# A change to a kernel

A Trainium2 kernel in Tile for eight cores. Each change is traced through the code before it is run; then its result is given, and at the end why.

## The inputs

From the reference program:

~~~python
kernel_name = 'mk_adj_resnorm_d2_adj_r2_dfb6c8'
~~~

The reference program's inputs, by name, type and shape, before any split over the cores:

~~~text
x: bfloat16 [128, 64, 384]
adj: bfloat16 [128, 64, 64]
L0_gnn_wq: bfloat16 [384, 384]
L0_gnn_bq: bfloat16 [384]
L0_gnn_wk: bfloat16 [384, 384]
L0_gnn_bk: bfloat16 [384]
L0_gnn_wv: bfloat16 [384, 384]
L0_gnn_bv: bfloat16 [384]
L0_gnn_wo: bfloat16 [384, 384]
L0_gnn_bo: bfloat16 [384]
L0_gnn_w1: bfloat16 [384, 1536]
L0_gnn_b1: bfloat16 [1536]
L0_gnn_w2: bfloat16 [1536, 384]
L0_gnn_b2: bfloat16 [384]
L0_gnn_alpha1: bfloat16 [384]
L0_gnn_gamma1: bfloat16 [384]
L0_gnn_alpha2: bfloat16 [384]
L0_gnn_gamma2: bfloat16 [384]
L1_gnn_Wl: bfloat16 [2, 384, 384]
L1_gnn_bl: bfloat16 [2, 384]
L1_gnn_Ws: bfloat16 [2, 384, 384]
L1_gnn_bs: bfloat16 [2, 384]
L1_gnn_Wr: bfloat16 [2, 384, 384]
L1_gnn_br: bfloat16 [2, 384]
L1_gnn_ln_w: bfloat16 [2, 384]
L1_gnn_ln_b: bfloat16 [2, 384]
~~~

## The kernel

This version passes the check below. Lines that stand in the diff are not repeated here, as marked.

~~~python
import concourse.tile as tile
import concourse.bass as bass
from concourse import mybir
from concourse.kernels.custom_comms.mesh import tile_mesh_allgather_device
BF = mybir.dt.bfloat16
F32 = mybir.dt.float32
ACTF = mybir.ActivationFunctionType
ALU = mybir.AluOpType
AX = mybir.AxisListType
D = 384
NP = 4
# ... lines 12 to 17 stand in the diff
    shape[axis] = n
    return a.to_broadcast(shape)
def kernel(tc: tile.TileContext, ins: dict, outs: list) -> None:
    nc = tc.nc
    out = outs[0].rearrange("b n d -> (b n) d")
    x = ins["x"].rearrange("b n d -> (b n) d")
    adj = ins["adj"]
    V, S, G, T = nc.vector, nc.scalar, nc.gpsimd, nc.tensor
    SC_ATT = 48 ** -0.5
    SC_GNN = 384 ** -0.5
    group = [list(range(8))]
# ... lines 29 to 36 stand in the diff
        nc.sync.dma_start(out=x_sb[:, 0:2, :], in_=xr[:, 0:2, :])
        nc.sync.dma_start(out=x_sb[:, 2:4, :], in_=xr[:, 2:4, :])
        def wload(nm, src, eng, kt=3, raw=False):
            if raw:
                t = wk.tile([128, kt, src.shape[1]], BF, name=nm, tag="raw", bufs=6)
            else:
                t = cst.tile([128, kt, src.shape[1]], BF, name=nm)
            eng.dma_start(out=t[:], in_=src.rearrange("(k p) d -> p k d", p=128))
            return t
        rows = cst.tile([32, 128], BF, name="rows")
        V.memset(rows[:], 0.0)
        wq_d = wload("wq_d", ins["L0_gnn_wq"], nc.scalar, raw=True)
        wk_d = wload("wk_d", ins["L0_gnn_wk"], nc.scalar, raw=True)
        for k, nm in enumerate(("L0_gnn_bq", "L0_gnn_bk", "L0_gnn_bv")):
            nc.scalar.dma_start(
                out=rows[4 * k:4 * k + 4].rearrange("p (h c) -> p h c", h=2)[:, :, 0:48],
                in_=ins[nm].rearrange("(p h c) -> p h c", h=2, c=48),
            )
        for nm, r0, n in (("L0_gnn_b1", 12, 12), ("L0_gnn_alpha1", 24, 3), ("L0_gnn_gamma1", 27, 3)):
            nc.scalar.dma_start(out=rows[r0:r0 + n], in_=ins[nm].rearrange("(r c) -> r c", c=128))
        adjA = cst.tile([128, NP, 2, 64], BF, name="adjA")
        adjr = adj.rearrange("(q s) i j -> s i q j", s=2)
        for s in range(2):
            nc.sync.dma_start(out=adjA[s * 64:(s + 1) * 64].rearrange("p a g j -> p (a g) j"), in_=adjr[s])
        wv_d = wload("wv_d", ins["L0_gnn_wv"], nc.sync)
        wo_p = cst.tile([128, 4, D], BF, name="wo_p")
        V.memset(wo_p[:], 0.0)
        wor = ins["L0_gnn_wo"].rearrange("(p h c) d -> h c p d", h=2, c=48)
        for hh in range(2):
            nc.sync.dma_start(out=wo_p[hh * 64:hh * 64 + 48], in_=wor[hh])
        rows2 = cst.tile([6, 128], BF, name="rows2")
        nc.scalar.dma_start(out=rows2[0:3], in_=ins["L1_gnn_ln_w"][0].rearrange("(r c) -> r c", c=128))
        nc.scalar.dma_start(out=rows2[3:6], in_=ins["L1_gnn_ln_b"][0].rearrange("(r c) -> r c", c=128))
        def brow(nm, src):
            t = cst.tile([128, D], BF, name=nm)
            nc.sync.dma_start(out=t[:], in_=(src if isinstance(src, bass.AP) else src[:]).partition_broadcast(128))
            return t
        bo_r = brow("bo_r", ins["L0_gnn_bo"])
        nc.sync.dma_start(out=x_sb[:, 4:8, :], in_=xr[:, 4:8, :])
        al1_r = brow("al1_r", ins["L0_gnn_alpha1"])
        ga1_r = brow("ga1_r", ins["L0_gnn_gamma1"])
        b2_r = brow("b2_r", ins["L0_gnn_b2"])
        w1 = wload("w1", ins["L0_gnn_w1"], nc.sync)
        wg_raw = []
        for l in range(2):
            for c in ("Wl", "Ws", "Wr"):
                wg_raw.append(wload(f"raw{c}{l}", ins[f"L1_gnn_{c}"][l], nc.sync, raw=True))
        w2 = wload("w2", ins["L0_gnn_w2"], nc.sync, kt=12)
        al2_r = brow("al2_r", ins["L0_gnn_alpha2"])
        ga2_r = brow("ga2_r", ins["L0_gnn_gamma2"])
        blr = cst.tile([128, 2, D], BF, name="blr")
        bs_row = cst.tile([1, 2, D], BF, name="bs_row")
        for l in range(2):
            nc.sync.dma_start(out=blr[0:64, l, :], in_=ins["L1_gnn_bl"][l].partition_broadcast(64))
            nc.sync.dma_start(out=blr[64:128, l, :], in_=ins["L1_gnn_br"][l].partition_broadcast(64))
        nc.sync.dma_start(out=bs_row[:], in_=ins["L1_gnn_bs"][:].unsqueeze(0))
        lnw_r = brow("lnw_r", ins["L1_gnn_ln_w"][1])
        lnb_r = brow("lnb_r", ins["L1_gnn_ln_b"][1])
        ident = cst.tile([128, 128], BF, name="ident")
        G.memset(ident[:], 0.0)
        G.affine_select(out=ident[:], in_=ident[:], compare_op=ALU.not_equal, fill=1.0, base=0,
                        pattern=[[-1, 128]], channel_multiplier=1)
        neghalf = cst.tile([128, 8], F32, name="neghalf")
        V.memset(neghalf[:], -0.5)
        ones = cst.tile([1, 128], BF, name="ones")
        V.memset(ones[:], 1.0)
        wq_p = cst.tile([128, 3, 8, 64], BF, name="wq_p")
        wk_p = cst.tile([128, 3, 8, 64], BF, name="wk_p")
        V.memset(wq_p[:, :, :, 48:64], 0.0)
        V.memset(wk_p[:, :, :, 48:64], 0.0)
        vbd = [cst.tile([128, 16, 2, 64], BF, name=f"vbd{i}") for i in range(2)]
        for t in vbd:
            V.memset(t[:], 0.0)
        V.tensor_copy(out=wq_p[:, :, :, 0:48], in_=wq_d[:].rearrange("p k (h c) -> p k h c", c=48))
        V.tensor_copy(out=wk_p[:, :, :, 0:48], in_=wk_d[:].rearrange("p k (h c) -> p k h c", c=48))
        pv_ps = P1([128, 38], BF, "pv_ps")
        T.transpose(pv_ps[:, 0:32], rows[:], ident[0:32, 0:32])
        T.transpose(pv_ps[:, 32:38], rows2[:], ident[0:6, 0:6])
        pv = cst.tile([128, 38], F32, name="pv")
        V.tensor_copy(out=pv[:], in_=pv_ps[:])
        bqs = cst.tile([128, 4], F32, name="bqs")
        V.tensor_scalar(out=bqs[:], in0=pv[:, 0:4], scalar1=SC_ATT, scalar2=None, op0=ALU.mult)
        bvT = cst.tile([128, 4], BF, name="bvT")
        V.tensor_copy(out=bvT[:], in_=pv[:, 8:12])
        BQ, BK, B1, AL1, GA1, LW, LB = 0, 4, 12, 24, 27, 32, 35
        ca_ps = P1([128, D], F32, "ca_ps")
        for hp in range(4):
            T.matmul(ca_ps[:], lhsT=bvT[:, hp:hp + 1].to_broadcast([128, 128]), rhs=wo_p[:, hp, :],
                     start=hp == 0, stop=hp == 3)
        c_att = cst.tile([128, D], BF, name="c_att")
        V.tensor_tensor(out=c_att[:], in0=ca_ps[:], in1=bo_r[:], op=ALU.add)
        gb_r = cst.tile([128, D], BF, name="gb_r")
        G.tensor_tensor(out=gb_r[:], in0=ga1_r[:], in1=b2_r[:], op=ALU.add)
        def pow_rstd(v, n, nm):
            r = wk.tile([128, n], F32, name=nm + "r")
            G.tensor_tensor(out=r[:], in0=v[:], in1=neghalf[:, 0:n], op=ALU.pow)
            return r
        def rstd_of(var_ap, n, mulc, eps, nm):
            v = wk.tile([128, n], F32, name=nm + "v")
            V.tensor_scalar(out=v[:], in0=var_ap, scalar1=mulc, scalar2=eps, op0=ALU.mult, op1=ALU.add)
# ... lines 137 to 152 stand in the diff
                    qp = P1([128, 512], F32, "qk_ps")
                    for k in range(3):
                        T.matmul(qp[:], lhsT=W[:, k, 2 * m:2 * m + 2, :].rearrange("p h c -> p (h c)"), rhs=xT[:, k, :],
                                 start=k == 0, stop=k == 2)
                    if eng == 0:
# ... lines 158 to 291 stand in the diff
            r2s = []
# ... lines 293 to 299 stand in the diff
                V.tensor_tensor(out=r2[:], in0=f2[:], in1=x1b[:, t], op=ALU.add)
# ... lines 301 to 306 stand in the diff
            for g in range(2):
                t = pr * 2 + g
                xg = wk.tile([128, D], BF, name="xg", tag="p384", bufs=8)
                G.tensor_tensor(out=xg[:], in0=x_sb[:, t], in1=ga2_r[:], op=ALU.add)
                y = wk.tile([128, D], BF, name="y", tag="v384", bufs=16)
                V.scalar_tensor_tensor(out=y[:], in0=r2s[g][:], scalar=rs[:, g:g + 1], in1=al2_r[:], op0=ALU.mult, op1=ALU.mult)
                y2 = wk.tile([128, D], BF, name="y2", tag="v384", bufs=16)
                V.tensor_tensor(out=y2[:], in0=y[:], in1=xg[:], op=ALU.add)
                st = wk.tile([128, 6], F32, name="st", bufs=4)
                V.bn_stats(out=st[:], in_=y2[:])
# ... lines 317 to 327 stand in the diff
        outr = out.rearrange("(r t p) d -> t p r d", r=8, p=128)
# ... lines 329 to 335 stand in the diff
                        tk = g * 128 + s * 64
                        T.matmul(up[s * 64:(s + 1) * 64, g, :], lhsT=h[:, k, tk:tk + 64], rhs=h[:, k, tk:tk + 64],
                                 start=k == 0 and g == 0, stop=k == 2, skip_group_check=True)
            nm = wk.tile([128, 2], F32, name="nm")
            V.tensor_reduce(out=nm[:], in_=up[:], axis=AX.X, op=ALU.max)
            nms = wk.tile([128, 2], F32, name="nms")
            V.tensor_scalar(out=nms[:], in0=nm[:], scalar1=-SC_GNN, scalar2=None, op0=ALU.mult)
            e = wk.tile([128, 2, 64], BF, name="e")
            z = wk.tile([128, 2], F32, name="z")
# ... lines 345 to 376 stand in the diff
                        for ci, W in enumerate((Wl, Wr)):
# ... lines 378 to 390 stand in the diff
                             start=False, stop=True, skip_group_check=True)
                st = wk.tile([128, 6], F32, name="stg", bufs=4)
                V.bn_stats(out=st[:], in_=cx[:])
                V.bn_aggr(out=mv[:, g, :], in_=st[:])
                cs.append(cx)
            vv = wk.tile([128, 2], F32, name="vv")
            V.scalar_tensor_tensor(out=vv[:], in0=den2[:], scalar=1e-12, in1=mv[:, :, 1], op0=ALU.mult, op1=ALU.add)
            rl = pow_rstd(vv, 2, "rlg")
            nmr = wk.tile([128, 2], F32, name="nmr")
            V.scalar_tensor_tensor(out=nmr[:], in0=mv[:, :, 0], scalar=-1.0, in1=rl[:], op0=ALU.mult, op1=ALU.mult)
            ns = []
            for g in range(2):
# ... lines 403 to 410 stand in the diff
                for k in range(3):
                    S.activation(out=hT[1][pr][:, k, :], in_=np_[:, k, :], func=ACTF.Relu,
                                 scale=pv[:, LW + k:LW + k + 1], bias=pv[:, LB + k:LB + k + 1])
                return
            E = V if pr == NP - 1 else G
            mf = wk.tile([128, 2, 2], F32, name="mvf")
            ys = []
            for g in range(2):
                t = pr * 2 + g
                q1 = wk.tile([128, D], BF, name="q1", tag="p384", bufs=8)
                E.tensor_tensor(out=q1[:], in0=ns[g][:], in1=lnw_r[:], op=ALU.mult)
                q2 = wk.tile([128, D], BF, name="q2", tag="p384", bufs=8)
                E.tensor_tensor(out=q2[:], in0=q1[:], in1=lnb_r[:], op=ALU.add)
                y = wk.tile([128, D], BF, name="yf", tag="v384", bufs=16)
                V.scalar_tensor_tensor(out=y[:], in0=q2[:], scalar=0.0, in1=h0[:, t], op0=ALU.max, op1=ALU.add)
                st = wk.tile([128, 6], F32, name="stf", bufs=4)
                V.bn_stats(out=st[:], in_=y[:])
                V.bn_aggr(out=mf[:, g, :], in_=st[:])
                ys.append(y)
            rf = rstd_of(mf[:, :, 1], 2, 1.0, 1e-5, "rlf")
            fin = wk.tile([128, 2, D], BF, name="fin", bufs=2)
            fall = wk.tile([128, 2, 8, D], BF, name="fall", tag="big", bufs=2)
            for g in range(2):
                V.tensor_scalar(out=fin[:, g], in0=ys[g][:], scalar1=mf[:, g, 0:1], scalar2=rf[:, g:g + 1],
                                op0=ALU.subtract, op1=ALU.mult)
# ... lines 436 to 450 stand in the diff
~~~

## The check

Each version is built for the chip and then run in the instruction-level simulator with its race detector on. The run must end, and the outputs must be finite and agree with the reference within bounds. A version can fail by a data race, a semaphore race, a deadlock, NaN or inf, wrong values, a read of memory that it has not written, or a refusal by the build. The simulator fills memory that was never written with NaN and refuses most reads of bytes that still belong to an earlier tile. Tile gives a tile its slot at its first write; tiles of one tag take their slots in the order in which the code first writes them, while other ready work may be reordered; a deadlock over slots is found when the kernel is built. The race detector takes semaphore waits and drains, with what follows from them, as order. Queue order serves between TensorE's matmuls and transposes, except in the row-tile case below; on another engine it does not order a compute instruction's write after an earlier compute instruction's read, whatever the distance. It also counts as data races, when nothing orders them, two engines on one PSUM bank and 32-partition quadrant, reads included; two matmuls from different row tiles of one tiling mode into one bank and quadrant; and two Pool instructions in which different Q7 cores both read or both write the same 16 partitions, the cores being counted from each operand's start partition. A wait on an engine's compute instruction covers its earlier compute instructions. Most reads of SBUF or PSUM bytes last written under another tensor's name are refused, padding included.

## Change 1, to the kernel above

~~~diff
--- before.py
+++ after.py
@@ -12,6 +12,13 @@
 SHARD = ("core_a", "core_b", "hbm")
 def input_shard_spec():
     return {"x": (SHARD, None, None), "adj": (SHARD, None, None)}
+SCHED = """
+q0*10 a0 a1 q1*4 a0 q1*2 a0 q1*2 a0 q1*2 a1 a2 a1 w*2 a1 a0 w*2 m
+a2 a3 a2 a1 w*2 a2 w*2 f0*3 a2 f0*2 a3 f0*2 a3 f0*2 a3 f0*3 y0 a3 y0 y1 f1*4 y0 y1 f1*4 y1 f1*4
+w*10 g00 y2 g01 g00*2 y2 g00 y3 g01*2 g00 y2 g01 g00 y3 g02 g01 y3
+g10 g02*2 g01 g03 g02 g10*2 g11 g02 g10 g03*2 g02 g10 g11*2 g03 g11 g12 g03 g10 g11 g03 g12*2 g13 g11 g12 g13*2 g12 g13 g12 g13 g13
+g00 g01 g02 g03 g10 g11 g12 g13 m
+"""
 def bc(ap, axis, n):
     a = ap.unsqueeze(axis)
     shape = list(a.shape)
@@ -29,8 +36,9 @@
     with tc.sbuf_pool(name="cst", bufs=1) as cst, tc.sbuf_pool(name="act", bufs=1) as act, tc.sbuf_pool(
         name="wk", bufs=2
     ) as wk, tc.psum_pool(name="ps", bufs=1) as ps:
-        def P1(shape, dt, nm):
-            return ps.tile(shape, dt, tag="bank", bufs=8, name=nm)
+        TAGS = {"m": 3, "s": 2, "t": 1, "o": 2}
+        def P1(shape, dt, nm, tag="m"):
+            return ps.tile(shape, dt, tag=tag, bufs=TAGS[tag], name=nm)
         NOSYNC = mybir.DependencyInfo(mybir.DependencyClass.NoSync, mybir.DependencyReason.DATA)
         x_sb = act.tile([128, 8, D], BF, name="x_sb")
         xr = x.rearrange("(t p) d -> p t d", p=128)
@@ -137,16 +145,20 @@
             return pow_rstd(v, n, nm)
         x1T = [act.tile([128, 3, 512], BF, name=f"x1T{c}") for c in range(2)]
         x1b = act.tile([128, 8, D], BF, name="x1b")
-        last_exp = None
-        for c in range(2):
+        st8 = {}
+        xTs, QKs = {}, {}
+        def qkv(c):
             xT = wk.tile([128, 3, 512], BF, name="xT", bufs=2)
+            xTs[c] = xT
             for p in range(2):
                 xp = P1([128, 3, 256], BF, "xT_ps")
                 for g in range(2):
                     for k in range(3):
                         T.transpose(xp[:, k, g * 128:(g + 1) * 128], x_sb[:, c * 4 + p * 2 + g, k * 128:(k + 1) * 128], ident[:])
                 V.tensor_copy(out=xT[:, :, p * 256:(p + 1) * 256], in_=xp[:])
+                yield
             QK = wk.tile([128, 2, 4, 512], BF, name="QK", tag="big", bufs=2)
+            QKs[c] = QK
             QT, KT = QK[:, 0], QK[:, 1]
             for m in range(4):
                 for (W, O, eng) in ((wq_p, QT, 0), (wk_p, KT, 1)):
@@ -158,134 +170,151 @@
                         S.activation(out=O[:, m, :], in_=qp[:], func=ACTF.Identity, bias=bqs[:, m:m + 1], scale=SC_ATT)
                     else:
                         V.tensor_scalar(out=O[:, m, :], in0=qp[:], scalar1=pv[:, BK + m:BK + m + 1], scalar2=None, op0=ALU.add)
-            for pp in range(2):
-                pr = c * 2 + pp
-                t0 = pp * 256
-                vb = vbd[pr % 2]
-                for g in range(2):
-                    vp = P1([128, 384], F32, "v_ps")
+                    yield
+        def attn(pr):
+            c, pp = pr // 2, pr % 2
+            t0 = pp * 256
+            vb = vbd[pr % 2]
+            for g in range(2):
+                vp = P1([128, 384], F32, "v_ps")
+                for s in range(2):
+                    tk = t0 + g * 128 + s * 64
+                    for k in range(3):
+                        for hh in range(2):
+                            T.matmul(
+                                vp[hh * 64:(hh + 1) * 64, s * 192:(s + 1) * 192],
+                                lhsT=xTs[c][:, k, tk:tk + 64],
+                                rhs=wv_d[:, k, :].rearrange("p (a h c) -> p a h c", h=2, c=48)[:, :, hh, :],
+                                start=k == 0, stop=k == 2)
+                for hh in range(2):
+                    S.copy(out=vb[hh * 64:(hh + 1) * 64, g * 8:(g + 1) * 8, hh, 0:48],
+                           in_=vp[hh * 64:(hh + 1) * 64].rearrange("p (a c) -> p a c", c=48))
+            sp = [P1([128, 8, 64], F32, f"s_ps{hh}", "s") for hh in range(2)]
+            for hh in range(2):
+                T.matmul(sp[hh][:].rearrange("p (g h) j -> p g h j", g=2), lhsT=ident[:], rhs=bc(adjA[:, pr], 2, 4),
+                         start=True, stop=False, skip_group_check=True)
+            for g in range(2):
+                for hp in range(4):
                     for s in range(2):
                         tk = t0 + g * 128 + s * 64
-                        for k in range(3):
-                            for hh in range(2):
-                                T.matmul(
-                                    vp[hh * 64:(hh + 1) * 64, s * 192:(s + 1) * 192],
-                                    lhsT=xT[:, k, tk:tk + 64],
-                                    rhs=wv_d[:, k, :].rearrange("p (a h c) -> p a h c", h=2, c=48)[:, :, hh, :],
-                                    start=k == 0, stop=k == 2)
-                    for hh in range(2):
-                        S.copy(out=vb[hh * 64:(hh + 1) * 64, g * 8:(g + 1) * 8, hh, 0:48],
-                               in_=vp[hh * 64:(hh + 1) * 64].rearrange("p (a c) -> p a c", c=48))
-                sp = [P1([128, 8, 64], F32, f"s_ps{hh}") for hh in range(2)]
-                for hh in range(2):
-                    T.matmul(sp[hh][:].rearrange("p (g h) j -> p g h j", g=2), lhsT=ident[:], rhs=bc(adjA[:, pr], 2, 4),
-                             start=True, stop=False, skip_group_check=True)
+                        for hh in range(2):
+                            T.matmul(
+                                sp[hh][s * 64:(s + 1) * 64, g * 4 + hp, :],
+                                lhsT=QKs[c][:, 0][hh * 64:hh * 64 + 48, hp, tk:tk + 64],
+                                rhs=QKs[c][:, 1][hh * 64:hh * 64 + 48, hp, tk:tk + 64],
+                                start=False, stop=True, skip_group_check=True)
+            mx = wk.tile([128, 2, 8], F32, name="mx")
+            ee = wk.tile([128, 8, 2, 64], BF, name="ee")
+            su = wk.tile([128, 16], F32, name="su")
+            for hh in range(2):
+                V.tensor_reduce(out=mx[:, hh, :], in_=sp[hh][:], axis=AX.X, op=ALU.max, negate=True)
+                for a in range(8):
+                    st8["exp"] = S.activation(out=ee[:, a, hh, :], in_=sp[hh][:, a, :], func=ACTF.Exp,
+                                              bias=mx[:, hh, a:a + 1])
+            V.tensor_reduce(out=su[:], in_=ee[:].rearrange("p a h j -> p (a h) j"), axis=AX.X, op=ALU.add)
+            rc = wk.tile([128, 16], BF, name="rc")
+            with nc.allow_low_precision("bf16 softmax weights"):
+                V.reciprocal(out=rc[:], in_=su[:])
+            Pm = wk.tile([128, 16, 64], BF, name="Pm")
+            V.tensor_tensor(out=Pm[:], in0=ee[:].rearrange("p a h j -> p (a h) j"), in1=bc(rc[:], 2, 64), op=ALU.mult)
+            yield
+            ptp = P1([128, 8, 128], BF, "pt_ps", "t")
+            for a in range(8):
+                T.transpose(ptp[:, a, :], Pm[:, 2 * a:2 * a + 2].rearrange("p h j -> p (h j)"), ident[:])
+            PT = wk.tile([128, 8, 128], BF, name="PT")
+            V.tensor_copy(out=PT[:], in_=ptp[:])
+            yield
+            ssq = wk.tile([128, 2], F32, name="ssq")
+            cTs = []
+            r1s = []
+            for g in range(2):
+                t = pr * 2 + g
+                cp = P1([128, 4, 128], F32, "c_ps", "o")
+                for hp in range(4):
+                    for s in range(2):
+                        T.matmul(cp[:, hp, s * 64:(s + 1) * 64], lhsT=vb[:, g * 8 + s * 4 + hp].rearrange("p h c -> p (h c)"),
+                                 rhs=PT[:, g * 4 + hp, s * 64:(s + 1) * 64], start=True, stop=True)
+                cT = wk.tile([128, 4, 128], BF, name="cT", bufs=4)
+                S.copy(out=cT[:], in_=cp[:])
+                cTs.append(cT)
+            yield
+            for g in range(2):
+                t = pr * 2 + g
+                cT = cTs[g]
+                xc = wk.tile([128, D], BF, name="xc", tag="p384", bufs=8)
+                G.tensor_tensor(out=xc[:], in0=x_sb[:, t], in1=c_att[:], op=ALU.add)
+                op_ = P1([128, D], F32, "o_ps", "o")
+                for hp in range(4):
+                    T.matmul(op_[:], lhsT=cT[:, hp, :], rhs=wo_p[:, hp, :], start=hp == 0, stop=hp == 3)
+                r1 = wk.tile([128, D], BF, name="r1", tag="v384", bufs=16)
+                V.tensor_tensor(out=r1[:], in0=op_[:], in1=xc[:], op=ALU.add)
+                jk = wk.tile([128, D], BF, name="jk", tag="jk", bufs=1)
+                S.activation(out=jk[:], in_=r1[:], func=ACTF.Square, accum_out=ssq[:, g:g + 1])
+                r1s.append(r1)
+            rs = rstd_of(ssq[:], 2, 1.0 / D, 1e-6, "rs1")
+            xns = []
+            for g in range(2):
+                xn = wk.tile([128, D], BF, name="xn", tag="v384", bufs=16)
+                V.tensor_scalar(out=xn[:], in0=r1s[g][:], scalar1=rs[:, g:g + 1], scalar2=None, op0=ALU.mult)
+                xns.append(xn)
+            yield
+            xnp = P1([128, 3, 256], BF, "xn_ps", "t")
+            for g in range(2):
+                t = pr * 2 + g
+                xn = xns[g]
+                for k in range(3):
+                    T.transpose(xnp[:, k, g * 128:(g + 1) * 128], xn[:, k * 128:(k + 1) * 128], ident[:])
+                xa = wk.tile([128, D], BF, name="xa", tag="p384", bufs=8)
+                G.tensor_tensor(out=xa[:], in0=xn[:], in1=al1_r[:], op=ALU.mult)
+                G.tensor_tensor(out=x1b[:, t], in0=xa[:], in1=gb_r[:], op=ALU.add)
+            for k in range(3):
+                V.tensor_scalar(out=x1T[c][:, k, t0:t0 + 256], in0=xnp[:, k, :], scalar1=pv[:, AL1 + k:AL1 + k + 1],
+                                scalar2=pv[:, GA1 + k:GA1 + k + 1], op0=ALU.mult, op1=ALU.add)
+        def masks():
+            m2 = cst.tile([128, 64], BF, name="m2")
+            m3 = cst.tile([128, 64], BF, name="m3")
+            id64 = cst.tile([128, 64], BF, name="id64")
+            G.memset(m2[:], 1.0)
+            G.memset(m3[:], 1.0)
+            G.affine_select(out=m2[:], in_=m2[:], compare_op=ALU.is_gt, fill=0.0, base=0, pattern=[[-1, 64]], channel_multiplier=1)
+            G.affine_select(out=m3[:], in_=m3[:], compare_op=ALU.is_gt, fill=0.0, base=64, pattern=[[1, 64]], channel_multiplier=-1)
+            V.tensor_copy(out=m2[64:128], in_=m3[64:128])
+            V.tensor_copy(out=id64[0:64], in_=ident[0:64, 0:64])
+            V.tensor_copy(out=id64[64:128], in_=ident[64:128, 64:128])
+            adjUL = cst.tile([128, NP * 2 * 2, 64], BF, name="adjUL")
+            adjD = cst.tile([128, NP * 2, 64], BF, name="adjD")
+            aT_ps = P1([128, NP, 2, 128], BF, "aT_ps")
+            for p in range(NP):
                 for g in range(2):
-                    for hp in range(4):
-                        for s in range(2):
-                            tk = t0 + g * 128 + s * 64
-                            for hh in range(2):
-                                T.matmul(
-                                    sp[hh][s * 64:(s + 1) * 64, g * 4 + hp, :],
-                                    lhsT=QT[hh * 64:hh * 64 + 48, hp, tk:tk + 64],
-                                    rhs=KT[hh * 64:hh * 64 + 48, hp, tk:tk + 64],
-                                    start=False, stop=True, skip_group_check=True)
-                mx = wk.tile([128, 2, 8], F32, name="mx")
-                ee = wk.tile([128, 8, 2, 64], BF, name="ee")
-                su = wk.tile([128, 8, 2], F32, name="su")
-                for hh in range(2):
-                    V.tensor_reduce(out=mx[:, hh, :], in_=sp[hh][:], axis=AX.X, op=ALU.max, negate=True)
-                    for a in range(8):
-                        last_exp = S.activation(out=ee[:, a, hh, :], in_=sp[hh][:, a, :], func=ACTF.Exp,
-                                                bias=mx[:, hh, a:a + 1], accum_out=su[:, a, hh:hh + 1])
-                rc = wk.tile([128, 16], BF, name="rc")
-                with nc.allow_low_precision("bf16 softmax weights"):
-                    V.reciprocal(out=rc[:], in_=su[:].rearrange("p a h -> p (a h)"))
-                Pm = wk.tile([128, 16, 64], BF, name="Pm")
-                V.tensor_tensor(out=Pm[:], in0=ee[:].rearrange("p a h j -> p (a h) j"), in1=bc(rc[:], 2, 64), op=ALU.mult)
-                ptp = P1([128, 8, 128], BF, "pt_ps")
-                for a in range(8):
-                    T.transpose(ptp[:, a, :], Pm[:, 2 * a:2 * a + 2].rearrange("p h j -> p (h j)"), ident[:])
-                PT = wk.tile([128, 8, 128], BF, name="PT")
-                V.tensor_copy(out=PT[:], in_=ptp[:])
-                ssq = wk.tile([128, 2], F32, name="ssq")
-                r1s = []
-                for g in range(2):
-                    t = pr * 2 + g
-                    cp = P1([128, 4, 128], F32, "c_ps")
-                    for hp in range(4):
-                        for s in range(2):
-                            T.matmul(cp[:, hp, s * 64:(s + 1) * 64], lhsT=vb[:, g * 8 + s * 4 + hp].rearrange("p h c -> p (h c)"),
-                                     rhs=PT[:, g * 4 + hp, s * 64:(s + 1) * 64], start=True, stop=True)
-                    cT = wk.tile([128, 4, 128], BF, name="cT", bufs=4)
-                    S.copy(out=cT[:], in_=cp[:])
-                    xc = wk.tile([128, D], BF, name="xc", tag="p384", bufs=8)
-                    G.tensor_tensor(out=xc[:], in0=x_sb[:, t], in1=c_att[:], op=ALU.add)
-                    op_ = P1([128, D], F32, "o_ps")
-                    for hp in range(4):
-                        T.matmul(op_[:], lhsT=cT[:, hp, :], rhs=wo_p[:, hp, :], start=hp == 0, stop=hp == 3)
-                    r1 = wk.tile([128, D], BF, name="r1", tag="v384", bufs=16)
-                    V.tensor_tensor(out=r1[:], in0=op_[:], in1=xc[:], op=ALU.add)
-                    jk = wk.tile([128, D], BF, name="jk", tag="jk", bufs=1)
-                    S.activation(out=jk[:], in_=r1[:], func=ACTF.Square, accum_out=ssq[:, g:g + 1])
-                    r1s.append(r1)
-                rs = rstd_of(ssq[:], 2, 1.0 / D, 1e-6, "rs1")
-                xnp = P1([128, 3, 256], BF, "xn_ps")
-                for g in range(2):
-                    t = pr * 2 + g
-                    xn = wk.tile([128, D], BF, name="xn", tag="v384", bufs=16)
-                    V.tensor_scalar(out=xn[:], in0=r1s[g][:], scalar1=rs[:, g:g + 1], scalar2=None, op0=ALU.mult)
-                    for k in range(3):
-                        T.transpose(xnp[:, k, g * 128:(g + 1) * 128], xn[:, k * 128:(k + 1) * 128], ident[:])
-                    xa = wk.tile([128, D], BF, name="xa", tag="p384", bufs=8)
-                    G.tensor_tensor(out=xa[:], in0=xn[:], in1=al1_r[:], op=ALU.mult)
-                    G.tensor_tensor(out=x1b[:, t], in0=xa[:], in1=gb_r[:], op=ALU.add)
-                for k in range(3):
-                    V.tensor_scalar(out=x1T[c][:, k, t0:t0 + 256], in0=xnp[:, k, :], scalar1=pv[:, AL1 + k:AL1 + k + 1],
-                                    scalar2=pv[:, GA1 + k:GA1 + k + 1], op0=ALU.mult, op1=ALU.add)
-        m2 = cst.tile([128, 64], BF, name="m2")
-        m3 = cst.tile([128, 64], BF, name="m3")
-        id64 = cst.tile([128, 64], BF, name="id64")
-        G.memset(m2[:], 1.0)
-        G.memset(m3[:], 1.0)
-        G.affine_select(out=m2[:], in_=m2[:], compare_op=ALU.is_gt, fill=0.0, base=0, pattern=[[-1, 64]], channel_multiplier=1)
-        G.affine_select(out=m3[:], in_=m3[:], compare_op=ALU.is_gt, fill=0.0, base=64, pattern=[[1, 64]], channel_multiplier=-1)
-        V.tensor_copy(out=m2[64:128], in_=m3[64:128])
-        V.tensor_copy(out=id64[0:64], in_=ident[0:64, 0:64])
-        V.tensor_copy(out=id64[64:128], in_=ident[64:128, 64:128])
-        adjUL = cst.tile([128, NP * 2 * 2, 64], BF, name="adjUL")
-        adjD = cst.tile([128, NP * 2, 64], BF, name="adjD")
-        aT_ps = P1([128, NP, 2, 128], BF, "aT_ps")
-        for p in range(NP):
-            for g in range(2):
-                for c in range(2):
-                    T.transpose(aT_ps[c * 64:(c + 1) * 64, p, g, :], adjA[:, p, g, :], ident[:])
-        V.tensor_tensor(out=adjUL[:], in0=aT_ps[:].rearrange("p a g (s i) -> p (a g s) i", s=2), in1=bc(m2[:], 1, 16), op=ALU.mult)
-        G.tensor_tensor(out=adjD[:], in0=adjA[:].rearrange("p a g j -> p (a g) j"), in1=bc(id64[:], 1, 8), op=ALU.mult)
-        wT = []
-        for i in range(6):
-            w = cst.tile([128, 3, D], BF, name=f"wT{i}")
-            for k in range(3):
-                wp = P1([128, 3, 128], BF, "w_ps")
-                for o in range(3):
-                    T.transpose(wp[:, o, :], wg_raw[i][:, o, k * 128:(k + 1) * 128], ident[:])
-                (S.copy if k == 0 else V.tensor_copy)(out=w[:, k, :], in_=wp[:].rearrange("p a b -> p (a b)"))
-            wT.append(w)
+                    for c in range(2):
+                        T.transpose(aT_ps[c * 64:(c + 1) * 64, p, g, :], adjA[:, p, g, :], ident[:])
+            V.tensor_tensor(out=adjUL[:], in0=aT_ps[:].rearrange("p a g (s i) -> p (a g s) i", s=2), in1=bc(m2[:], 1, 16), op=ALU.mult)
+            G.tensor_tensor(out=adjD[:], in0=adjA[:].rearrange("p a g j -> p (a g) j"), in1=bc(id64[:], 1, 8), op=ALU.mult)
+            mk.update(adjUL=adjUL, adjD=adjD)
+            yield
+        mk = {}
+        wT = [cst.tile([128, 3, D], BF, name=f"wT{i}") for i in range(6)]
+        def gw():
+            for i in range(6):
+                for k in range(3):
+                    wp = P1([128, 3, 128], BF, "w_ps")
+                    for o in range(3):
+                        T.transpose(wp[:, o, :], wg_raw[i][:, o, k * 128:(k + 1) * 128], ident[:])
+                    (S.copy if k == 0 else V.tensor_copy)(out=wT[i][:, k, :], in_=wp[:].rearrange("p a b -> p (a b)"))
+                    yield
         h0 = act.tile([128, 8, D], BF, name="h0")
         hT = [[wk.tile([128, 3, 256], BF, name=f"hT{l}_{p}", tag="hT", bufs=8) for p in range(NP)] for l in range(2)]
-        fTs = []
-        last_silu = None
-        for c in range(2):
+        fTs = {}
+        def ff1(c):
             fT = wk.tile([128, 12, 512], BF, name="fT", tag="big", bufs=2)
-            fTs.append(fT)
+            fTs[c] = fT
             for m in range(12):
                 fp = P1([128, 512], F32, "f_ps")
                 for k in range(3):
-                    mi = T.matmul(fp[:], lhsT=w1[:, k, m * 128:(m + 1) * 128], rhs=x1T[c][:, k, :], start=k == 0, stop=k == 2)
-                    if k == 0:
-                        tc.add_manual_dep(mi.ins, last_exp.ins.name, NOSYNC, reason="psum slots")
-                last_silu = S.activation(out=fT[:, m, :], in_=fp[:], func=ACTF.Silu, bias=pv[:, B1 + m:B1 + m + 1])
-                tc.add_manual_dep(last_silu.ins, last_exp.ins.name, NOSYNC, reason="act table order")
+                    T.matmul(fp[:], lhsT=w1[:, k, m * 128:(m + 1) * 128], rhs=x1T[c][:, k, :], start=k == 0, stop=k == 2)
+                st8["silu"] = S.activation(out=fT[:, m, :], in_=fp[:], func=ACTF.Silu, bias=pv[:, B1 + m:B1 + m + 1])
+                tc.add_manual_dep(st8["silu"].ins, st8["exp"].ins.name, NOSYNC, reason="act table order")
+                yield
         def ff2(pr):
             fT = fTs[pr // 2]
             ssq2 = wk.tile([128, 2], F32, name="ssq2")
@@ -293,7 +322,7 @@
             for g in range(2):
                 t = pr * 2 + g
                 tk = (pr % 2) * 256 + g * 128
-                f2 = P1([128, D], F32, "f2_ps")
+                f2 = P1([128, D], F32, "f2_ps", "o")
                 for m in range(12):
                     T.matmul(f2[:], lhsT=fT[:, m, tk:tk + 128], rhs=w2[:, m, :], start=m == 0, stop=m == 11)
                 r2 = wk.tile([128, D], BF, name="r2", tag="v384", bufs=16)
@@ -301,6 +330,8 @@
                 jk = wk.tile([128, D], BF, name="jk2", tag="jk", bufs=1)
                 S.activation(out=jk[:], in_=r2[:], func=ACTF.Square, accum_out=ssq2[:, g:g + 1])
                 r2s.append(r2)
+                if g == 0:
+                    yield
             rs = rstd_of(ssq2[:], 2, 1.0 / D, 1e-6, "rs2")
             mv = wk.tile([128, 2, 2], F32, name="mv")
             ys = []
@@ -317,11 +348,14 @@
                 V.bn_aggr(out=mv[:, g, :], in_=st[:])
                 ys.append(y2)
             rl = rstd_of(mv[:, :, 1], 2, 1.0, 1e-5, "rl")
-            hp_ = P1([128, 3, 256], BF, "h_ps")
             for g in range(2):
                 t = pr * 2 + g
                 V.tensor_scalar(out=h0[:, t], in0=ys[g][:], scalar1=mv[:, g, 0:1], scalar2=rl[:, g:g + 1],
                                 op0=ALU.subtract, op1=ALU.mult)
+            yield
+            hp_ = P1([128, 3, 256], BF, "h_ps", "t")
+            for g in range(2):
+                t = pr * 2 + g
                 for k in range(3):
                     T.transpose(hp_[:, k, g * 128:(g + 1) * 128], h0[:, t, k * 128:(k + 1) * 128], ident[:])
             V.tensor_copy(out=hT[0][pr][:], in_=hp_[:])
@@ -329,7 +363,7 @@
         def gnn(l, pr):
             Wl, Ws, Wr = wT[l * 3:(l + 1) * 3]
             h = hT[l][pr]
-            up = P1([128, 2, 64], F32, "u_ps")
+            up = P1([128, 2, 64], F32, "u_ps", "s")
             for k in range(3):
                 for g in range(2):
                     for s in range(2):
@@ -345,32 +379,13 @@
             for g in range(2):
                 ei = S.activation(out=e[:, g, :], in_=up[:, g, :], func=ACTF.Exp, bias=nms[:, g:g + 1], scale=SC_GNN,
                                   accum_out=z[:, g:g + 1])
-                tc.add_manual_dep(ei.ins, last_silu.ins.name, NOSYNC, reason="act table order")
-            ep = P1([128, 2, 128], BF, "e_ps")
-            for g in range(2):
-                for c in range(2):
-                    T.transpose(ep[c * 64:(c + 1) * 64, g, :], e[:, g, :], ident[:])
-            UL = wk.tile([128, 2, 128], BF, name="UL")
-            V.tensor_tensor(out=UL[:], in0=ep[:],
-                            in1=adjUL[:, pr * 4:pr * 4 + 4, :].rearrange("p (g s) i -> p g (s i)", g=2), op=ALU.mult)
-            dl = wk.tile([128, 64], BF, name="dl", bufs=1)
-            sd = wk.tile([128, 2], F32, name="sd")
-            dg = wk.tile([128, 2], F32, name="dg")
-            for g in range(2):
-                V.scalar_tensor_tensor(out=dl[:], in0=e[:, g, :], scalar=1.0, in1=adjD[:, pr * 2 + g, :],
-                                       op0=ALU.mult, op1=ALU.mult, accum_out=dg[:, g:g + 1])
-            for g in range(2):
-                V.scalar_tensor_tensor(out=dl[:], in0=e[:, g, :], scalar=1.0, in1=adjA[:, pr, g, :],
-                                       op0=ALU.mult, op1=ALU.mult, accum_out=sd[:, g:g + 1])
-            den = wk.tile([128, 2], F32, name="den")
-            V.scalar_tensor_tensor(out=den[:], in0=z[:], scalar=1e-10, in1=sd[:], op0=ALU.mult, op1=ALU.add)
-            den2 = wk.tile([128, 2], F32, name="den2")
-            V.tensor_tensor(out=den2[:], in0=den[:], in1=den[:], op=ALU.mult)
-            mv = wk.tile([128, 2, 2], F32, name="mvg")
-            cs = []
+                tc.add_manual_dep(ei.ins, st8["silu"].ins.name, NOSYNC, reason="act table order")
+            yield
+            hlrs = []
             for g in range(2):
                 tk = g * 128
-                hlr = wk.tile([128, 2, D], BF, name="hlr", bufs=4)
+                hlr = wk.tile([128, 2, D], BF, name="hlr", bufs=6)
+                hlrs.append(hlr)
                 for s in range(2):
                     lr = P1([128, D], F32, "lr_ps")
                     for k in range(3):
@@ -378,13 +393,40 @@
                             T.matmul(lr[ci * 64:(ci + 1) * 64, :], lhsT=h[:, k, tk + s * 64:tk + s * 64 + 64], rhs=W[:, k, :],
                                      start=k == 0, stop=k == 2)
                     V.tensor_tensor(out=hlr[:, s, :], in0=lr[:], in1=blr[:, l, :], op=ALU.add)
+                yield
+            ep = P1([128, 2, 128], BF, "e_ps", "t")
+            for g in range(2):
+                for c in range(2):
+                    T.transpose(ep[c * 64:(c + 1) * 64, g, :], e[:, g, :], ident[:])
+            UL = wk.tile([128, 2, 128], BF, name="UL")
+            V.tensor_tensor(out=UL[:], in0=ep[:],
+                            in1=mk["adjUL"][:, pr * 4:pr * 4 + 4, :].rearrange("p (g s) i -> p g (s i)", g=2), op=ALU.mult)
+            dl = wk.tile([128, 64], BF, name="dl", bufs=1)
+            sd = wk.tile([128, 2], F32, name="sd")
+            dg = wk.tile([128, 2], F32, name="dg")
+            for g in range(2):
+                V.scalar_tensor_tensor(out=dl[:], in0=e[:, g, :], scalar=1.0, in1=mk["adjD"][:, pr * 2 + g, :],
+                                       op0=ALU.mult, op1=ALU.mult, accum_out=dg[:, g:g + 1])
+            for g in range(2):
+                V.scalar_tensor_tensor(out=dl[:], in0=e[:, g, :], scalar=1.0, in1=adjA[:, pr, g, :],
+                                       op0=ALU.mult, op1=ALU.mult, accum_out=sd[:, g:g + 1])
+            den = wk.tile([128, 2], F32, name="den")
+            V.scalar_tensor_tensor(out=den[:], in0=z[:], scalar=1e-10, in1=sd[:], op0=ALU.mult, op1=ALU.add)
+            den2 = wk.tile([128, 2], F32, name="den2")
+            V.tensor_tensor(out=den2[:], in0=den[:], in1=den[:], op=ALU.mult)
+            yield
+            mv = wk.tile([128, 2, 2], F32, name="mvg")
+            cs = []
+            for g in range(2):
+                tk = g * 128
+                hlr = hlrs[g]
                 hs_ps = P1([128, D], F32, "hs_ps")
                 T.matmul(hs_ps[:], lhsT=ones[:], rhs=bs_row[:, l, :], start=True, stop=False)
                 for k in range(3):
                     T.matmul(hs_ps[:], lhsT=h[:, k, tk:tk + 128], rhs=Ws[:, k, :], start=False, stop=k == 2)
                 hsd = wk.tile([128, D], BF, name="hsd", bufs=4)
                 S.activation(out=hsd[:], in_=hs_ps[:], func=ACTF.Identity, scale=dg[:, g:g + 1])
-                cx = P1([128, D], F32, "cx_ps")
+                cx = P1([128, D], F32, "cx_ps", "o")
                 T.matmul(cx[:], lhsT=ident[:], rhs=hsd[:], start=True, stop=False, skip_group_check=True)
                 for s in range(2):
                     T.matmul(cx[s * 64:(s + 1) * 64, :], lhsT=UL[:, g, s * 64:(s + 1) * 64], rhs=hlr[:, s, :],
@@ -403,8 +445,9 @@
                 n_ = wk.tile([128, D], BF, name="n_", tag="v384", bufs=16)
                 S.activation(out=n_[:], in_=cs[g][:], func=ACTF.Identity, scale=rl[:, g:g + 1], bias=nmr[:, g:g + 1])
                 ns.append(n_)
+            yield
             if l == 0:
-                np_ = P1([128, 3, 256], BF, "n_ps")
+                np_ = P1([128, 3, 256], BF, "n_ps", "t")
                 for g in range(2):
                     for k in range(3):
                         T.transpose(np_[:, k, g * 128:(g + 1) * 128], ns[g][:, k * 128:(k + 1) * 128], ident[:])
@@ -436,15 +479,18 @@
             for g in range(2):
                 tile_mesh_allgather_device(tc, fall[:, g], fin[:, g], "R p f -> S p R f", replica_groups=group)
                 nc.sync.dma_start(out=outr[pr * 2 + g], in_=fall[:, g])
-        ff2(0)
-        ff2(1)
-        gnn(0, 0)
-        gnn(0, 1)
-        ff2(2)
-        gnn(1, 0)
-        ff2(3)
-        gnn(1, 1)
-        gnn(0, 2)
-        gnn(0, 3)
-        gnn(1, 2)
-        gnn(1, 3)
+        gens = {"w": gw(), "m": masks()}
+        for c in range(2):
+            gens[f"q{c}"] = qkv(c)
+            gens[f"f{c}"] = ff1(c)
+        for p in range(NP):
+            gens[f"a{p}"] = attn(p)
+            gens[f"y{p}"] = ff2(p)
+            for l in range(2):
+                gens[f"g{l}{p}"] = gnn(l, p)
+        for tok in SCHED.split():
+            n, _, k = tok.partition("*")
+            for _ in range(int(k or 1)):
+                next(gens[n], None)
+        for g_ in gens.values():
+            assert next(g_, 0) == 0
~~~

### Trace

1. Hunks in order.
 - `SCHED` string added: a static emission order.
 - `P1` goes from one tag `bank` (8 slots) to `m` 3, `s` 2, `t` 1, `o` 2.
 - `qkv(c)` and `attn(pr)` become generators. Softmax sums `su` become `[128, 16]`, from a VectorE reduce of `ee` instead of `accum_out`.
 - `masks()`, `gw()` and `ff1(c)` become generators. `wT` is made up front, and the matmul NoSync edge "psum slots" is gone.
 - `ff2` gains two yields; `f2_ps` uses `o`, `h_ps` uses `t`.
 - `gnn` gains five yields. The `hlr` work moves ahead of the transposes of `e`, with `bufs=6` instead of 4. `u_ps` uses `s`; `e_ps` and `n_ps` use `t`; `cx_ps` uses `o`.
 - The tail of direct calls is replaced by a driver loop over tokens and a closing assert.

2. PSUM size. 3+2+1+2 = 8 slots. The largest tiles are `aT_ps` at 4*2*128*2 = 2048 B, `pt_ps` at 8*128*2 = 2048 B and the fp32 [128,512] tiles at 2048 B. Each fits one bank, and the Trainium skill's PSUM page gives 8 banks of 2 KiB per partition. Exact fit.

3. Does every generator run to its end? `assert next(g_, 0) == 0` fails if one still yields None.
 - `qkv` has 2+8 = 10 yields: `q0*10`; q1 gets 4+2+2+2 = 10.
 - `ff1` has 12: f0 gets 3+2+2+2+3 = 12, f1 gets 4+4+4.
 - `gw` has 18: 2+2+2+2+10 = 18.
 - `attn` has 4 yields, so 5 segments: a0 five times in line one, a1 four plus one, a2 one plus four, a3 five in line two.
 - `ff2` has 3 segments: three tokens for each of y0 to y3.
 - `gnn` has 6 segments: g00 1+2+1+1+1; g01 five in line three plus one; g02 1+2+1+1+1; g03, g10, g11, g12 and g13 six each.
 - The last line's extra tokens use `next(gens[n], None)`, harmless on a finished generator, and the second `m` ends `masks`. The assert holds.

4. Emission order fixes the meaning, because Tile draws dependencies from it. Is any read emitted before its write?
 - a0 and a1 segment 1 follow `q0*10`; the first a2 follows the tenth q1.
 - `ff1(0)` reads `x1T[0]`, written by a0 and a1 segment 5; a1's fifth token precedes `f0*3`. a2 and a3 segment 5 precede the first `f1*4`.
 - y0 starts after the twelfth f0; y2 starts after all f1.
 - `gnn` needs `wT` (18 w done before the first g00), `mk["adjUL"]` (m in line one) and `hT[0][pr]`: y0 and y1 finish before line three, the third y2 precedes g02, and the third y3 precedes g03.
 - g10 follows the sixth g00, g11 the sixth g01, g12 the sixth g02, g13 the sixth g03.
 - `st8["exp"]` at f0 is already a3's, and `st8["silu"]` at g00 is the last of f1. No read comes early.

5. Explicitly shared `vbd`: a2 segment 1 overwrites `vbd[0]`, read by a0 segment 3; a0's third token comes well before a2's first. a3 segment 1 overwrites `vbd[1]`; line one's `a1 a2 a1 w*2 a1` holds a1's second, third and fourth tokens, so its segment 3 is already emitted. The WAR edges point the right way.

6. New `su`: `V.tensor_reduce(out=su[:], in_=ee[:].rearrange("p a h j -> p (a h) j"), ...)`. All 16 blocks `ee[:, a, hh, :]` are written first by the Exp loop. The index a*2+h matches `Pm`'s in0 and `rc`. The output is fp32, both operands are in SBUF, and the reduced axis is free. Legal, and numerically it sums the same rounded weights that are normalised.

7. Tag `big`, 2 slots: QK0, QK1, fT0, fT1, then four `fall`. fT0 needs QK0's readers, a0 and a1 segment 1, emitted earlier. fT1 needs a2 and a3 segment 1, also before f1. `fall` of g10 needs y0 and y1 done, and that of g11 needs y2 and y3 done; both hold. No cycle.

8. Attention tags with 2 slots. `Pm` is written in segment 1 and read in 2; a2's first follows a0's second, and a3's first follows a1's second. `PT`, `cT` (4 slots) and `ssq` are used in neighbouring segments with at most two pairs live. `xn` lives in `v384` with 16 slots; a0's two wait across four tiles of a1. Fine.

9. Tag `hlr`, 6 slots: segments 2 and 3 write, segment 5 reads. The peak is g00 with g01, g02 with g10, g10 with g03, g03 with g11, or g12 with g13: four tiles, so six suffice. `UL`, `dg` and `den2` span segments 4 to 5; the tightest stretch is g03, g11 segment 4, then g03 segment 5, g11 segment 5, before g12 segment 4. Two live, two slots.

10. Tags `e` and `z`, 2 slots, segment 1 to 4. First-write order: g00, g01, g02, g10, g03, g11, g12, g13. Line four reads `g10 g02*2 g01 g03 g02`: g03 segment 1 is emitted before g02 segment 4, while g02 and g10 hold both slots. Is that a deadlock? g02 segment 4 needs `ep` in `t`, `UL`, `dl`, `sd`, `dg`, `mk` and g02's own `e`, none of which waits for g03's Exp. Similarly g11 segment 1 precedes g10 segment 4, which needs nothing from g11. Meanwhile g03's `up` occupies one `s` slot, and g11's takes the one freed by g10's Exp.

11. Does such a release, later in the code than the waiter, build? Other ready work may be reordered, so g02 segment 4 goes ahead. The unchanged loading code has the same shape by its own lines: `raw` has 6 slots and 8 tiles, and the seventh load is emitted before the copies that read `wq_d`. The wait is finite, with no cycle.

12. PSUM tags. Every `m`, `s`, `t` and `o` tile is filled and evacuated within one segment. `cx` keeps both `o` slots until `n_` of the same segment, where `rl` needs only those two. The `f_ps` tiles wait for Silu, held behind a3's last Exp. a3's `v_ps` comes earlier in tag `m`, so the removed matmul edge is not needed to prevent a cycle.

13. PSUM hazards: `sp[hh]` still gives each row tile hh its own bank, and `lr`, `up` and `vp` keep full-row operands with column tiles. The start flags are unchanged. No new pair in one bank lacks a dependency.

14. SBUF: the growth is two `hlr` slots, 3072 B. The main sums are about 68.5 kB in `cst`, 24.6 kB in `act` and 112 kB in `wk`, near 205000 B against 212992 (the skill's SBUF page: about 208 KiB usable). More than 5 KiB remains.

15. Weighing: the riskiest new access is g03's write of `e` and `z` into slots still read by g02 segment 4. It closes because that segment's operands, from `ep` to `den2`, depend on nothing in g03. A build refusal over space is a smaller residue. The forecast is that the version ends and agrees with the reference.

Verdict before the run: it passes the check (chance of passing: 86 in 100).

### Result

The version passed the check.

## Why change 1 passed

A near version deadlocked:

~~~text
concourse.bass_interp.DeadlockException: Deadlock detected!
Tile cx_ps_2287 (needed by I-2288, InstMatmult from kernel.py::430) is waiting for a slot of tag 'o' of pool 'ps' (bufs=2); all of that tag's slots are held by cx_ps_2216, cx_ps_2273.
Tile den2_2409 (needed by I-2410, InstTensorTensor from kernel.py::416) is waiting for a slot of tag 'den2' (without tag= or offset=, a tile's tag is its name) of pool 'wk' (bufs=2); all of that tag's slots are held by den2_2143, den2_2185.
If the tiles on a line above must be live at the same time, raise bufs= for their tag or give some of them another tag.
[cut]
~~~

From that version to this one:

~~~diff
--- before.py
+++ after.py
@@ -16,7 +16,7 @@
 q0*10 a0 a1 q1*4 a0 q1*2 a0 q1*2 a0 q1*2 a1 a2 a1 w*2 a1 a0 w*2 m
 a2 a3 a2 a1 w*2 a2 w*2 f0*3 a2 f0*2 a3 f0*2 a3 f0*2 a3 f0*3 y0 a3 y0 y1 f1*4 y0 y1 f1*4 y1 f1*4
-w*10 g00 y2 g01 g00*2 y2 g00 y3 g01*2 g00 g01 g00 y2 g01 g00 y3 g01 g02 g00 g01 y3
-g10 g02*2 g01 g03 g02 g10*2 g11 g02 g10 g03*2 g02 g10 g11*2 g02 g03 g10 g11 g12 g03 g10 g11 g03 g12*2 g11 g03 g13 g12 g11 g13*2 g12 g13 g12 g13 g12 g13
-g00 g01 g02 g03 g10 g11 g12 g13 g13 g13
+w*10 g00 y2 g01 g00*2 y2 g00 y3 g01*2 g00 y2 g01 g00 y3 g02 g01 y3
+g10 g02*2 g01 g03 g02 g10*2 g11 g02 g10 g03*2 g02 g10 g11*2 g03 g11 g12 g03 g10 g11 g03 g12*2 g13 g11 g12 g13*2 g12 g13 g12 g13 g13
+g00 g01 g02 g03 g10 g11 g12 g13 m
 """
 def bc(ap, axis, n):
@@ -436,6 +436,4 @@
                 V.bn_aggr(out=mv[:, g, :], in_=st[:])
                 cs.append(cx)
-                if g == 0:
-                    yield
             vv = wk.tile([128, 2], F32, name="vv")
             V.scalar_tensor_tensor(out=vv[:], in0=den2[:], scalar=1e-12, in1=mv[:, :, 1], op0=ALU.mult, op1=ALU.add)
~~~

The easiest place to break is the pair of `cx_ps` tiles in `gnn`. `cx = P1([128, D], F32, "cx_ps", "o")` has two slots. Both tiles stay live until the `n_` activations, because `S.activation(out=n_[:], in_=cs[g][:], ...)` takes its scale from `rl`, which needs `mv` of both.

Here no `yield` stands between the two `cx` tiles, and the next one comes after `ns`. Whatever the token order, each pair writes its two tiles consecutively, so in this `SCHED` it can finish and free both.

The near version has `if g == 0:` / `yield` after `cs.append(cx)`, and its `SCHED` reads `g03 g10 g11 g03`. Counting seven segments there, g03 writes its first `cx`, g10 only does its last step, g11 writes its first, then g03 wants its second. The message shows this: `cx_ps_2287` waits for 'o', held by `cx_ps_2216` and `cx_ps_2273`, likely g03's second tile behind g03's and g11's first. The `den2` line likely follows: g12 waits for the copies g03 and g11 still need for `vv`.

The rules come from the code (`TAGS` gives 'o' two slots), the stated first-write order of a tag, and the message. The fault was found at build, so nothing reached a chip.

The trace in hindsight. The forecast was right. Step 12 decided it: "`cx` keeps both `o` slots until `n_` of the same segment" is the property that the near version lost. The last step instead named g03's `e` and `z` as the riskiest access; that risk closes as step 10 says, but the near run points to 'o' and `den2`.

Recounted: six segments per `gnn`, the token totals, four live `hlr` tiles, 3072 B of growth, eight PSUM slots.

The pass settles the doubts of steps 10, 11 and 14 on slot reordering and space for this build. Steps 10 and 11 rested on reordering that the rules allow and that the `raw` loads cited in step 11 already need in the kernel that passed.

To carry over. When a generator-based schedule interleaves blocks sharing a pool tag, check that no `yield` falls between the first and last tile a block must hold together, unless the slots cover every block that can be suspended there.
